# A change to a kernel

A Trainium2 kernel in Tile. Each change is traced through the code before it is run; then its result is given, and at the end why.

## The reference

~~~python
import numpy as np
import jax
import jax.numpy as jnp
def _softmax(x, axis=-1):
    return jax.nn.softmax(x, axis=axis)
def _gelu(x):
    return jax.nn.gelu(x, approximate=True)
def _silu(x):
    return jax.nn.silu(x)
def _sigmoid(x):
    return jax.nn.sigmoid(x)
def _layernorm(x, axis=-1, eps=1e-05):
    m = jnp.mean(x, axis=axis, keepdims=True)
    v = jnp.var(x, axis=axis, keepdims=True)
    return (x - m) / jnp.sqrt(v + eps)
def _scatter_add(tgt, idx, src, axis=0):
    return tgt.at[idx].add(src)
def _segment_sum(src, seg, n):
    return jax.ops.segment_sum(src, seg, n)
kernel_name = 'mk_adaln_ffn_d1_seqx_r4_a64aa8'
def setup_inputs(seed: int=0):
    np.random.seed(seed)
    _w = jnp.asarray
    def _rec_inputs():
        import jax
        import jax.numpy as jnp
        _rk = jax.random.key(seed)
        x = -0.000125 + 0.9999 * jax.random.normal(jax.random.fold_in(_rk, 1), (8, 256, 1024), jnp.float32)
        _lenS = 256 - jax.random.randint(jax.random.fold_in(_rk, 7), (8,), 0, max(1, 256 // 4) + 1, jnp.int32)
        _lenS2 = 256 - jax.random.randint(jax.random.fold_in(_rk, 8), (8,), 0, max(1, 256 // 4) + 1, jnp.int32)
        itok_B_3_7 = jax.random.randint(jax.random.fold_in(_rk, 11), (8,), 3, 8, jnp.int32)
        return (x, itok_B_3_7)
    x, itok_B_3_7 = _rec_inputs()
    def _L0_cond_setup():
        import jax, jax.numpy as jnp
        import numpy as np
        MAX_LORAS, OUT, IN = (8, 1024, 1024)
        B, S = (4, 512)
        key = jax.random.key(seed)
        k1, k2, k3 = jax.random.split(key, 3)
        x = jax.random.normal(k1, (B, S, IN), dtype=jnp.float32)
        weight = jax.random.normal(k2, (MAX_LORAS, OUT, IN), dtype=jnp.float32) * 0.02
        adapter_ids = jax.random.randint(k3, (B,), 0, MAX_LORAS, dtype=jnp.int32)
        return {'x': x, 'weight': weight, 'adapter_ids': adapter_ids}
    _L0_cond_all = _L0_cond_setup()
    _L0_cond_in = {k: v for k, v in _L0_cond_all.items() if k in ('weight',)}
    del _L0_cond_all
    def _L0_ffn_setup():
        import jax, jax.numpy as jnp
        import numpy as np
        HIDDEN = 1024
        MOE_INTER = 256
        SHARED_INTER = 1024
        NUM_EXPERTS = 16
        TOP_K = 2
        def _moe_forward(x, gate_w, w_gate_up, w_down, shared_w_gate_up, shared_w_down):
            orig_shape = x.shape
            x2 = x.reshape(-1, orig_shape[-1])
            gu_s = x2 @ shared_w_gate_up.T
            g_s, u_s = jnp.split(gu_s, 2, axis=-1)
            shared_out = jax.nn.silu(g_s) * u_s @ shared_w_down.T
            logits = x2 @ gate_w.T
            probs = jax.nn.softmax(logits, axis=-1)
            topk_vals, topk_idx = jax.lax.top_k(probs, TOP_K)
            topk_vals = topk_vals / jnp.sum(topk_vals, axis=-1, keepdims=True)
            combine = jnp.sum(jax.nn.one_hot(topk_idx, NUM_EXPERTS, dtype=x2.dtype) * topk_vals[..., None], axis=1)
            gu = jnp.einsum('th,eih->eti', x2, w_gate_up)
            g, u = jnp.split(gu, 2, axis=-1)
            act = jax.nn.silu(g) * u
            out_e = jnp.einsum('eti,ehi->eth', act, w_down)
            moe_out = jnp.einsum('eth,te->th', out_e, combine)
            return (moe_out + shared_out).reshape(orig_shape)
        key = jax.random.key(seed)
        ks = jax.random.split(key, 6)
        s = 0.02
        hidden_states = jax.random.normal(ks[0], (2, 512, HIDDEN), dtype=jnp.float32)
        gate_w = jax.random.normal(ks[1], (NUM_EXPERTS, HIDDEN), dtype=jnp.float32) * s
        w_gate_up = jax.random.normal(ks[2], (NUM_EXPERTS, 2 * MOE_INTER, HIDDEN), dtype=jnp.float32) * s
        w_down = jax.random.normal(ks[3], (NUM_EXPERTS, HIDDEN, MOE_INTER), dtype=jnp.float32) * s
        shared_w_gate_up = jax.random.normal(ks[4], (2 * SHARED_INTER, HIDDEN), dtype=jnp.float32) * s
        shared_w_down = jax.random.normal(ks[5], (HIDDEN, SHARED_INTER), dtype=jnp.float32) * s
        return {'hidden_states': hidden_states, 'gate_w': gate_w, 'w_gate_up': w_gate_up, 'w_down': w_down, 'shared_w_gate_up': shared_w_gate_up, 'shared_w_down': shared_w_down}
    _L0_ffn_all = _L0_ffn_setup()
    _L0_ffn_in = {k: v for k, v in _L0_ffn_all.items() if k in ('gate_w', 'w_gate_up', 'w_down', 'shared_w_gate_up', 'shared_w_down')}
    del _L0_ffn_all
    return {'x': x, 'itok_B_3_7': itok_B_3_7, 'L0_cond_weight': _L0_cond_in['weight'], 'L0_ffn_gate_w': _L0_ffn_in['gate_w'], 'L0_ffn_w_gate_up': _L0_ffn_in['w_gate_up'], 'L0_ffn_w_down': _L0_ffn_in['w_down'], 'L0_ffn_shared_w_gate_up': _L0_ffn_in['shared_w_gate_up'], 'L0_ffn_shared_w_down': _L0_ffn_in['shared_w_down']}
def reference(x, itok_B_3_7, L0_cond_weight, L0_ffn_gate_w, L0_ffn_w_gate_up, L0_ffn_w_down, L0_ffn_shared_w_gate_up, L0_ffn_shared_w_down):
    import jax
    import jax.numpy as jnp
    def _L0_cond_ref(x, weight, adapter_ids):
        import jax, jax.numpy as jnp
        import numpy as np
        MAX_LORAS, OUT, IN = (8, 1024, 1024)
        B, S = (4, 512)
        w = weight[adapter_ids]
        return jnp.einsum('bsi,boi->bso', x, w)
    def _L0_ffn_ref(hidden_states, gate_w, w_gate_up, w_down, shared_w_gate_up, shared_w_down):
        import jax, jax.numpy as jnp
        import numpy as np
        HIDDEN = 1024
        MOE_INTER = 256
        SHARED_INTER = 1024
        NUM_EXPERTS = 16
        TOP_K = 2
        def _moe_forward(x, gate_w, w_gate_up, w_down, shared_w_gate_up, shared_w_down):
            orig_shape = x.shape
            x2 = x.reshape(-1, orig_shape[-1])
            gu_s = x2 @ shared_w_gate_up.T
            g_s, u_s = jnp.split(gu_s, 2, axis=-1)
            shared_out = jax.nn.silu(g_s) * u_s @ shared_w_down.T
            logits = x2 @ gate_w.T
            probs = jax.nn.softmax(logits, axis=-1)
            topk_vals, topk_idx = jax.lax.top_k(probs, TOP_K)
            topk_vals = topk_vals / jnp.sum(topk_vals, axis=-1, keepdims=True)
            combine = jnp.sum(jax.nn.one_hot(topk_idx, NUM_EXPERTS, dtype=x2.dtype) * topk_vals[..., None], axis=1)
            gu = jnp.einsum('th,eih->eti', x2, w_gate_up)
            g, u = jnp.split(gu, 2, axis=-1)
            act = jax.nn.silu(g) * u
            out_e = jnp.einsum('eti,ehi->eth', act, w_down)
            moe_out = jnp.einsum('eth,te->th', out_e, combine)
            return (moe_out + shared_out).reshape(orig_shape)
        return _moe_forward(hidden_states, gate_w, w_gate_up, w_down, shared_w_gate_up, shared_w_down)
    x = x + _L0_ffn_ref(_L0_cond_ref(x, L0_cond_weight, itok_B_3_7), L0_ffn_gate_w, L0_ffn_w_gate_up, L0_ffn_w_down, L0_ffn_shared_w_gate_up, L0_ffn_shared_w_down)
    return x
_drawn_inputs = setup_inputs
def setup_inputs(seed=0):
    import zlib
    import numpy as np
    out = dict(_drawn_inputs(seed))
    spreads = {}
    factors = {'L0_ffn_gate_w': 2.98, 'L0_ffn_w_gate_up': 2.81, 'L0_ffn_w_down': 2.802}
    for name, (base, spread) in spreads.items():
        noise = np.random.default_rng([zlib.crc32(name.encode()), seed]).standard_normal(out[name].shape)
        drawn = base * np.exp(spread * noise) if base else spread * noise
        out[name] = jnp.asarray(drawn.astype(out[name].dtype))
    for name, factor in factors.items():
        out[name] = (out[name] * factor).astype(out[name].dtype)
    return out
~~~

## The kernel

This version passes the check below. Parts that the changes do not touch are left out, as marked.

~~~python
from contextlib import ExitStack, nullcontext
import concourse.bass as bass
import concourse.tile as tile
from concourse import mybir
from concourse.bass import ds
from concourse.masks import make_identity, make_upper_triangular
from concourse._compat import with_exitstack
F32 = mybir.dt.float32
FR = mybir.dt.float32r
BF = mybir.dt.bfloat16
I32 = mybir.dt.int32
AF = mybir.ActivationFunctionType
ALU = mybir.AluOpType
AX = mybir.AxisListType
P = 128
B, S, H = 8, 256, 1024
T = B * S
E, I, SI = 16, 256, 1024
NA = 8
NC = H // P
GN = 4
GT = T // GN
NB = GT // P
CAPS = (304, 296, 288, 288, 280, 280, 272, 272, 264, 264, 264, 256, 256, 256, 256, 256)
CAP = max(CAPS)
MAIN = 2 * P
ENTRIES = -(-CAP // 32) * 32
SLOTS = -(-(T + CAP) // ENTRIES) * ENTRIES
ROWS = [-(-cap // 32) * 32 for cap in CAPS]
ROW0 = [sum(ROWS[:n]) for n in range(E + 1)]
ZROW = ROW0[E]
PAD = 4 * T
@with_exitstack
def adapter_moe_kernel(ctx: ExitStack, tc: tile.TileContext, xT, x, itok, wc, gate, wgu, wd, sgu, sd, out):
    nc = tc.nc
    def pool(name, bufs, side="left"):
        p = tc.tile_pool(name=name, bufs=bufs, side=side, reuse_waits="tile")
        return p, p.__enter__()
    def close(*ps):
        for p in ps:
            p[0].__exit__(None, None, None)
    rpad = pool("rpad", 1, "right")
    rpad[1].tile([P, 120], F32, tag="rpad", name="rpad")
    cpool = ctx.enter_context(tc.tile_pool(name="cpool", bufs=1))
    wst = ctx.enter_context(tc.tile_pool(name="wst", bufs=4))
    whl = ctx.enter_context(tc.tile_pool(name="whl", bufs=5))
    ttp = ctx.enter_context(tc.tile_pool(name="ttp", bufs=1))
    mid = ctx.enter_context(tc.tile_pool(name="mid", bufs=2))
    sml = ctx.enter_context(tc.tile_pool(name="sml", bufs=2))
    lpad = ctx.enter_context(tc.tile_pool(name="lpad", bufs=1))
    lpad.tile([P, 48], F32, tag="lpad", name="lpad")
    pacc = ctx.enter_context(tc.tile_pool(name="pacc", bufs=1, space=bass.MemoryType.PSUM))
    psm = ctx.enter_context(tc.tile_pool(name="psm", bufs=1, space=bass.MemoryType.PSUM))
    dram = ctx.enter_context(tc.tile_pool(name="dram", bufs=1, space=bass.MemoryType.DRAM))
    y_d = dram.tile([T // P + 1, 4, P, 256], F32, tag="y_d", name="y_d")
    comb_d = dram.tile([T + P, E], F32, tag="comb_d", name="comb_d")
    tab_d = dram.tile([E * SLOTS, 2], I32, tag="tab_d", name="tab_d")
    os_d = dram.tile([ZROW + 16, H], F32, tag="os_d", name="os_d")
    xs_d = dram.tile([T, H], F32, tag="xs_d", name="xs_d")
    ss_d = dram.tile([4, 4, P, 1024], F32, tag="ss_d", name="ss_d")
    banks = [pacc.tile([P, 512], F32, tag=f"acc{k}", name=f"acc{k}") for k in range(7)]
    turn = [0]
    def bank():
        turn[0] += 1
        return banks[turn[0] % 7]
    last_cast, last_split, last_load = [None], [None], [None]
    in_order = [True]
    def split(hi, lo, src):
        last_cast[0] = nc.scalar.copy(hi, src).ins
        last_split[0] = nc.vector.tensor_tensor(lo, src, hi.bitcast(F32), op=ALU.subtract).ins
        return last_split[0]
    def held(*works):
        with tc.issue_after(last_split[0]):
            for work in works:
                work()
    last_product = [None]
    homes, loads, last_gather, marks = [whl], [0], [None], []
    between = []
    def load_first(xsrc, wsrc, staged):
        pieces = []
        for src, (stage, tag) in ((xsrc, staged), (wsrc, (wst, "wst"))):
            st = stage.tile([P, 1024], F32, tag=tag, name="st")
            loads[0] += 1
            pieces.append((src, st, homes[loads[0] % len(homes)].tile([P, 2, 1024], FR, tag="whl", name="hl")))
# ... lines 85 to 91 left out
    def load_w(src, staged=(wst, "wst")):
        st = staged[0].tile([P, 1024], F32, tag=staged[1], name="st")
        loads[0] += 1
        hl = homes[loads[0] % len(homes)].tile([P, 2, 1024], FR, tag="whl", name="hl")
        with tc.issue_after(last_load[0].ins) if in_order[0] else nullcontext():
            last_load[0] = nc.sync.dma_start(st, src)
        end = split(hl[:, 0, :], hl[:, 1, :], st)
        work = between.pop(0) if between else None
        if work:
            with tc.issue_after(end):
                work()
        return hl
    def after_loads(work):
        def later():
            with tc.issue_after(last_load[0].ins):
                work()
        return later
    def mm3(ps, lhs, rhs, first, last):
        nc.tensor.matmul(ps, lhs[0], rhs[0], start=first, stop=False)
        nc.tensor.matmul(ps, lhs[0], rhs[1], start=False, stop=False)
        last_product[0] = nc.tensor.matmul(ps, lhs[1], rhs[0], start=False, stop=last).ins
    cpool.tile([P, 96], F32, tag="cpad", name="cpad")
    gpk = cpool.tile([P, NC * 2 * E + P + 80], FR, tag="gpk", name="gpk")
    tri = cpool.tile([P, P], BF, tag="tri", name="tri")
    ones = cpool.tile([P, P], BF, tag="ones", name="ones")
    it_sb = cpool.tile([1, B], I32, tag="it_sb", name="it_sb")
    last_load[0] = nc.sync.dma_start(it_sb, itok)
    nc.gpsimd.memset(ones, 1.0)
    warm = psm.tile([P, 4, P], F32, tag="sm", name="warm")
    for k in range(16):
        nc.tensor.matmul(warm, ones, ones[:, :].rearrange("p (o n) -> p o n", o=1).to_broadcast([P, 4, P]), start=True, stop=True)
    cpool.tile([P, 80], F32, tag="cpad1", name="cpad1")
    ident = cpool.tile([P, 2 * E], F32, tag="ident", name="ident")
    tid = [cpool.tile([P, T // P, 2], I32, tag=f"tid{r}", name=f"tid{r}") for r in range(2)]
    rev = cpool.tile([P, NB, E], F32, tag="rev", name="rev")
    caps = cpool.tile([P, E], F32, tag="caps", name="caps")
    row0 = cpool.tile([P, E], F32, tag="row0", name="row0")
    oneh = [cpool.tile([P, T // P, E], BF, tag=f"oneh{r}", name=f"oneh{r}") for r in range(2)]
    ranks = [cpool.tile([P, T // P], F32, tag=f"ranks{r}", name=f"ranks{r}") for r in range(2)]
    places = [cpool.tile([P, T // P], I32, tag=f"places{r}", name=f"places{r}") for r in range(2)]
    s1i = cpool.tile([P, T // P], I32, tag="s1i", name="s1i")
    s2i = cpool.tile([P, T // P], I32, tag="s2i", name="s2i")
    c1, c2 = (t[:, :, 1:2].bitcast(F32).rearrange("p a o -> p (a o)") for t in tid)
    seg = cpool.tile([P, 1], F32, tag="seg", name="seg")
    msum = cpool.tile([P, E], BF, tag="msum", name="msum")
    cw = cpool.tile([P, 2, E], F32, tag="cw", name="cw")
    cwt = cpool.tile([P, ENTRIES // 32, 32], F32, tag="cwt", name="cwt")
    ix = cpool.tile([P, E, 10], I32, tag="ix", name="ix")
    def constants(ring):
# ... lines 141 to 143 left out
        tri_f = ring.tile([P, 1024], F32, tag="op", name="tri_f")
# ... lines 145 to 149 left out
        rt = ring.tile([P, 1024], I32, tag="op", name="rt")
# ... lines 151 to 160 left out
    def tables(ring):
        gst = ring.tile([P, 1024], F32, tag="op", name="gst")
        gv.append(gst[:, : NC * E].rearrange("p (c e) -> p c e", c=NC))
        nc.sync.dma_start(gv[0], gate)
        ti = ring.tile([P, 1024], I32, tag="op", name="ti")
        tw = ti[:, : 2 * E * SLOTS // P].rearrange("p (f o) -> p f o", o=2)
        nc.gpsimd.memset(tw[:, :, 0], PAD)
        nc.gpsimd.memset(tw[:, :, 1], 0)
        nc.sync.dma_start(tab_d.rearrange("(p f) o -> p f o", p=P), tw)
    def gate_operands():
        gs = gpk[:, : NC * 2 * E].rearrange("p (c l e) -> p l c e", c=NC, l=2)
        split(gs[:, 0], gs[:, 1], gv[0])
    def zeros(ys):
        zr = ys.tile([P, 1024], F32, tag="yr", name="zr")
        nc.gpsimd.memset(zr, 0.0)
        nc.gpsimd.dma_start(y_d[T // P].rearrange("a p f -> p a f"), zr[:, :].rearrange("p (a f) -> p a f", a=4))
        nc.gpsimd.dma_start(comb_d[T : T + P, :], zr[:, :E])
        nc.gpsimd.dma_start(os_d[ZROW : ZROW + 16, :], zr[:16, :])
    def transpose_to(dst, r, nt):
        nc.vector.transpose(
            dst.rearrange("p b (t i) -> p t b i", t=nt),
            r[:, : nt * 256].rearrange("p (t b j) -> p t b j", t=nt, b=NC),
        )
    tt = ttp.tile([P, 2, 1024], F32, tag="tt", name="tt")
    side = [0]
    def transposed(r, nt):
        side[0] ^= 1
        tv = tt[:, side[0], : NC * 32 * nt].rearrange("p (b n) -> p b n", b=NC)
        transpose_to(tv, r, nt)
        return tv
    def transpose_rows(yt, r, nt, n, off):
        tv = transposed(r, nt)
        split(yt[:, 0, :, off : off + n], yt[:, 1, :, off : off + n], tv[:, :, :n])
    def cond(b, rows, staged=(wst, "wst")):
        aid = []
        def weights(k):
            if not aid:
                aid.append(nc.values_load(it_sb[0:1, b : b + 1], engines=(mybir.EngineType.SP,), min_val=0, max_val=NA - 1))
            return wc[ds(aid[0], 1), k].rearrange("a p f -> p (a f)")
        if b == 0:
            x0, w0 = load_first(lambda: xT[b, :, 0, :], lambda: weights(0), staged)
            xt = [x0]
        else:
            xt, w0 = [load_w(xT[b, :, 0, :], staged)], None
        yrow = [rows.tile([P, 1024], F32, tag="yrow", name=f"yrow{k}") for k in range(2)]
        for h in range(2):
            ps = [bank() for k in range(2)]
            for q in range(4):
                if h == 0 and q == 2:
                    xt.append(load_w(xT[b, :, 1, :], staged))
                w = w0 if w0 and h == q == 0 else load_w(weights(h * 4 + q))
                for k in range(2):
# ... lines 213 to 226 left out
    def route_part(lp, n0, get, n, chunks=range(NC)):
        for c in chunks:
            for l in range(2):
                nc.tensor.matmul(
                    lp[:, n0 : n0 + n],
                    gpk[:, c * 2 * E : c * 2 * E + P],
                    get(c)[l],
                    start=(c == 0 and l == 0),
                    stop=(c == NC - 1 and l == 1),
                )
    def route(g, lp):
        ls = mid.tile([P, 512], F32, tag="mid", name="ls")
        nc.scalar.copy(ls[: 2 * E, :], lp[: 2 * E, :])
        lt = psm.tile([P, NB, 2 * E], F32, tag="sm", name="lt")
        for k in range(NB):
            nc.tensor.transpose(lt[:, k, :], ls[: 2 * E, k * P : (k + 1) * P], ident[: 2 * E, :])
        def t3(name):
            return sml.tile([P, NB, E], F32, tag=name, name=name, bufs=1)
        def t2(name, dt=F32):
            return sml.tile([P, NB], dt, tag=name, name=name, bufs=1)
        def bc(a):
            return a[:, :].rearrange("p (n o) -> p n o", o=1).to_broadcast([P, NB, E])
# ... lines 249 to 252 left out
        v.tensor_tensor(lg, lt[:, :, 0:E], lg, op=ALU.add)
        mx, sm, rs = t2("mx"), t2("sm_"), t2("rs")
        v.tensor_reduce(mx, lg, axis=AX.X, op=ALU.max)
        v.tensor_tensor(lg, lg, bc(mx), op=ALU.subtract)
        nc.scalar.activation(pr, lg, AF.Exp)
        v.tensor_reduce(sm, pr, axis=AX.X, op=ALU.add)
        v.reciprocal(rs, sm)
        v.tensor_tensor(pr, pr, bc(rs), op=ALU.mult)
        m, kk = [t2("m1"), t2("m2")], [t2("k1"), t2("k2")]
        for r in range(2):
# ... lines 263 to 280 left out
        mk = sml.tile([P, NB, E], BF, tag="mk", name="mk", bufs=1)
        v.tensor_tensor(mk, oh[0], oh[1], op=ALU.add)
        rk = psm.tile([P, NB, E], F32, tag="sm", name="rk")
# ... lines 284 to 312 left out
    def scatter(g):
        with tc.issue_after(last_rows[0]):
            scatter_now(g)
    def scatter_now(g):
        for r in range(2):
            for tb in range(g * NB, (g + 1) * NB):
                i = nc.gpsimd.indirect_dma_start(
                    out=tab_d[:, :],
                    out_offset=bass.IndirectOffsetOnAxis(ap=places[r][:, tb : tb + 1], axis=0),
                    in_=tid[r][:, tb, :],
                    in_offset=None,
                ).ins
                for j in marks:
                    tc.declare_no_dep(i, j, reason="different places")
                marks.append(i)
    last_rows = [None]
    def y_block(tb, ys):
        r = ys.tile([P, 1024], F32, tag="yr", name="yr")
        last_rows[0] = nc.gpsimd.dma_start(r, y_d[tb].rearrange("a (i t) f -> (a i) (t f)", t=4)).ins
        return r
    def operand_half(ring, src, k):
        op = ring.tile([P, 2, 2, 512], FR, tag="op", name="op")
        split(op[:, 0], op[:, 1], src[:, 2 * k : 2 * k + 2, :])
        return op
    def operand(ring, src):
        return [operand_half(ring, src, k) for k in range(2)]
    def chunk(ops, c):
        return [ops[c // 2][:, l, c % 2, :] for l in range(2)]
    lps = {}
    def half_works(g, k, src):
        t = []
        def operands():
            for q in range(2):
                rb = whl.tile([P, 2, 4, 2 * P], FR, tag="whl", name="rb")
                split(rb[:, 0], rb[:, 1], src[:, 4 * q : 4 * q + 4, :])
                t.append(rb)
        def products():
            if k == 0:
                lps[g] = logits()
            with tc.issue_after(last_product[0]):
                route_part(lps[g], k * 2 * P, lambda c: [t[c // 4][:, l, c % 4, :] for l in range(2)], 2 * P)
        return operands, products
    def half_steps(g, k, src):
        t = []
        def operands():
            t.append(whl.tile([P, 2, 4, 2 * P], FR, tag="whl", name="rb"))
            q = len(t) - 1
            split(t[q][:, 0], t[q][:, 1], src[:, 4 * q : 4 * q + 4, :])
        def products():
            q = len(t) - 1
            if k == q == 0:
                lps[g] = logits()
            with tc.issue_after(last_product[0]):
                route_part(lps[g], k * 2 * P, lambda c: [t[q][:, l, c % 4, :] for l in range(2)], 2 * P, range(4 * q, 4 * q + 4))
        return operands, both(products, operands), products
    def choices(g):
        return lambda: route(g, lps[g])
    def batch_rows(b, ys, dst):
        def work(r, k):
            return lambda: transpose_to(dst[:, :, k * P : (k + 1) * P], r, 4)
        return [work(y_block(2 * b + k, ys), k) for k in range(2)]
    def logits():
        return psm.tile([P, GT], F32, tag="sm", name="lp")
    def both(*works):
        def work():
            for w in works:
                w()
        return work
    class Up:
        def __init__(self, first, raw, X, S, G, ring, ys, g0):
            self.t1 = self.t4 = None
            self.first, self.raw, self.X, self.S, self.G, self.ring, self.ys, self.g0 = first, raw, X, S, G, ring, ys, g0
            if first:
                s, at = ([a[:, 2 * k : 2 * k + 2, :].rearrange("p a n -> p (a n)") for k in range(a.shape[1] // 2)] for a in (S, self.half(0, 0)))
                self.spare = [s, s, s[2:] + at, [s[3]] + at + [None]]
        def rows(self, n):
            for k in range(2):
                for work in batch_rows((self.g0 + n) * 2 + k, self.ys, self.place(n, k)):
                    work()
        def place(self, n, k):
            return self.raw[n][:, :, k * 2 * P : (k + 1) * 2 * P]
        def half(self, k, n):
            return self.raw[n][:, 4 * k : 4 * k + 4, :]
        def begin(self):
            both(*self.begin_work())()
        def begin_work(self):
            self.b11, self.b21 = [], []
            return [lambda t=t, r=r, k=k: t.append(operand_half(self.ring, self.half(r, 0), k)) for r, t in enumerate((self.b11, self.b21)) for k in range(2)]
        def sums_work(self):
            def work(a, b, c):
                return lambda: nc.vector.tensor_tensor(a, b, c, op=ALU.subtract)
            works = []
            for k in range(2):
                q = slice(2 * k, 2 * k + 2)
                b11, b12, b21, b22 = (self.half(r, n)[:, q, :] for r, n in ((0, 0), (0, 1), (1, 0), (1, 1)))
                t = self.S[:, q, :]
                works += [work(b12, b12, b11), work(t, b22, b12), work(b21, b21, t), work(b11, t, b11)]
            return [works[k] for k in (0, 4, 1, 2, 3, 5, 6, 7)]
        def sums_operands(self):
            self.t2 = operand(self.ring, self.S[:, 0:4, :])
            self.t3 = operand(self.ring, self.half(0, 0))
        def sums(self):
            for work in self.sums_work():
                work()
            self.sums_operands()
        def product(self, ps, w, m, ops, first):
            for c in range(4):
                lhs = [w[:, l, (4 * m + c) * P : (4 * m + c + 1) * P] for l in range(2)]
                rhs = chunk(ops, c)
                for i, (x, y) in enumerate(((0, 0), (0, 1), (1, 0))):
                    last_product[0] = nc.tensor.matmul(ps, lhs[x], rhs[y], start=(first and c == 0 and i == 0), stop=(c == 3 and i == 2), skip_group_check=True).ins
        def sums_fetch(self, u):
            a = self.spare[u]
            if a[3] is None:
                a[3] = wst.tile([P, 1024], F32, tag="wst", name="a22")
            for st, src in zip(a, ((0, 0), (1, 0), (0, 1), (1, 1))):
                nc.sync.dma_start(st, sgu[src[0], src[1], u])
        def sums_weights(self, u):
            a11, a21, a12, a22 = self.spare[u]
            def sum_to(i, a, b, c, op=ALU.subtract):
                nc.vector.tensor_tensor(a, b, c, op=op)
                nc.gpsimd.dma_start(ss_d[i, u], a)
            def one():
                sum_to(2, a11, a11, a21)
                sum_to(0, a21, a21, a22, ALU.add)
            def two():
                sum_to(1, a22, a22, a11)
                sum_to(3, a12, a12, a22)
            return one, two
        def sum_operand(self, st):
            hl = whl.tile([P, 2, 1024], FR, tag="whl", name="shl")
            split(hl[:, 0, :], hl[:, 1, :], st)
            return hl
        def stage_a(self, u):
            w1, w2 = load_w(sgu[0, 0, u]), load_w(sgu[0, 1, u])
            ps = [bank() for m in range(2)]
            for m in range(2):
                self.product(ps[m], w1, m, self.b11, True)
                nc.scalar.copy(self.X[:, 2 * u + m, :], ps[m])
            for m in range(2):
                self.product(ps[m], w2, m, self.b21, False)
                nc.scalar.activation(self.G[:, 2 * u + m, :], ps[m], AF.Silu)
        def seeded(self, u):
            ps = [bank() for m in range(2)]
            with tc.issue_after(last_cast[0]):
                for m in range(2):
                    nc.scalar.copy(ps[m], self.X[:, 2 * u + m, :])
            return ps
        def stage_b(self, u, made=False):
            if made:
                w1, w2 = (self.sum_operand(self.spare[u][k]) for k in (3, 0))
            else:
                w1, w2 = load_w(ss_d[1, u]), load_w(ss_d[2, u])
            ps = self.seeded(u)
            for m in range(2):
                self.product(ps[m], w1, m, self.t2, False)
                nc.scalar.copy(self.S[:, 2 * u + m, :], ps[m])
            for m in range(2):
                self.product(ps[m], w2, m, self.t3, False)
                nc.scalar.copy(self.X[:, 2 * u + m, :], ps[m])
        def operand_work(self, name, k, n):
            t = []
            setattr(self, name, t)
            return [lambda q=q: t.append(operand_half(self.ring, self.half(k, n), q)) for q in range(2)]
        def stage_c(self, u):
            if u == 0 and not self.t4:
                self.t4 = operand(self.ring, self.half(1, 0))
            w = load_w(sgu[1, 1, u])
            ps = self.seeded(u)
            for m in range(2):
                f = 2 * u + m
                self.product(ps[m], w, m, self.t4, False)
                nc.vector.tensor_tensor(self.G[:, f, :], self.G[:, f, :], ps[m], op=ALU.mult)
# ... lines 486 to 501 left out
        def end_d(self):
            u, ps, w = self.open
            for m in range(2):
                f = 2 * u + m
                self.product(ps[m], w, m, self.b22, False)
                nc.vector.tensor_tensor(self.S[:, f, :], ps[m], self.S[:, f, :], op=ALU.add)
                nc.scalar.activation(self.S[:, f, :], self.S[:, f, :], AF.Silu)
                nc.vector.tensor_tensor(self.S[:, f, :], self.S[:, f, :], self.X[:, f, :], op=ALU.mult)
    last_sum = [None]
    def down_quarter(ring, h, q):
        t = ring.tile([P, 2, 2, 512], FR, tag="op", name="ht")
        split(t[:, 0], t[:, 1], h[:, 2 * q : 2 * q + 2, :])
        return t
    def down_rows(g, ys, queue):
        acc = []
        def work():
            acc.extend(ys.tile([P, 1024], F32, tag=t, name="acc") for t in ("yr", "yrow") * 2)
            with tc.issue_after(last_load[0].ins if queue is nc.sync else last_cast[0]):
                for k in range(NB):
                    queue.dma_start(acc[k], x[g * GT + k * P : g * GT + (k + 1) * P, :])
        return acc, work
    def shared_down(g, h, ring, acc, dst):
        ht = None
        ts = [slice(g * GT + k * P, g * GT + (k + 1) * P) for k in range(NB)]
        for n in range(2):
            ps = [bank() for k in range(NB)]
            hs = slice(n * 512, (n + 1) * 512)
            if ht is None:
                ht = [down_quarter(ring, h, q) for q in range(4)]
            for q in range(4):
                w = load_w(sd[n, q])
                for k in range(NB):
                    for ci in range(2):
                        c = 2 * q + ci
                        mm3(
                            ps[k],
                            [ht[q][:, l, ci, k * P : (k + 1) * P] for l in range(2)],
                            [w[:, l, ci * 512 : (ci + 1) * 512] for l in range(2)],
                            c == 0,
                            c == NC - 1,
                        )
            for k in range(NB):
                last_sum[0] = nc.vector.tensor_tensor(acc[k][:, hs], ps[k], acc[k][:, hs], op=ALU.add).ins
                nc.sync.dma_start(dst[ts[k], hs], acc[k][:, hs])
    class DownPair:
        def __init__(self, h, raw):
            self.h = [[h[n][:, 4 * k : 4 * k + 4, :] for k in range(2)] for n in range(2)]
            self.r = [raw[n][:, 4 * k : 4 * k + 4, :] for n in range(2) for k in range(2)]
        def flat(self, k, t):
            return self.r[k][:, 2 * t : 2 * t + 2, :].rearrange("p a n -> p (a n)")
        def weights(self, k, n):
            return [load_w(sd[n, 2 * k + t]) for t in range(2)]
        def loaded(self, k, n, t):
            st = wst.tile([P, 1024], F32, tag="wst", name="st")
            with tc.issue_after(last_load[0].ins):
                last_load[0] = nc.sync.dma_start(st, sd[n, 2 * k + t])
            return st
        def fetch(self):
            for t in range(2):
                nc.sync.dma_start(self.flat(0, t), sd[0, t])
                nc.sync.dma_start(self.flat(1, t), sd[1, 2 + t])
        def t1(self, t):
            nc.vector.tensor_tensor(self.flat(0, t), self.loaded(0, 1, t), self.flat(0, t), op=ALU.subtract)
        def t2(self, t):
            nc.vector.tensor_tensor(self.flat(1, t), self.flat(1, t), self.flat(0, t), op=ALU.subtract)
        def s3(self, t):
            q = slice(2 * t, 2 * t + 2)
            nc.vector.tensor_tensor(self.r[2][:, q, :], self.h[0][0][:, q, :], self.h[1][0][:, q, :], op=ALU.subtract)
        def s12(self, t):
            q = slice(2 * t, 2 * t + 2)
            (a11, a12), (a21, a22) = self.h
            nc.vector.tensor_tensor(a21[:, q, :], a21[:, q, :], a22[:, q, :], op=ALU.add)
            nc.vector.tensor_tensor(self.r[3][:, q, :], a21[:, q, :], a11[:, q, :], op=ALU.subtract)
        def work(self, f):
            return [lambda t=t: f(t) for t in range(2)]
        def product(self, ps, ops, ws, first):
            for t in range(2):
                for k in range(NB):
# ... lines 580 to 591 left out
        def run(self, g, ring, acc, dst):
            (a11, a12), (a21, a22) = self.h
            r = self.r
            def made(st):
                hl = whl.tile([P, 2, 1024], FR, tag="whl", name="shl")
                split(hl[:, 0, :], hl[:, 1, :], st)
                return hl
            def banks4():
                return [bank() for k in range(NB)]
            def copies(to, ps):
                for k in range(NB):
                    nc.scalar.copy(to[:, k, :], ps[k])
            def add(n, m, a):
                hs = slice(m * 512, m * 512 + 512)
                for k in range(NB):
                    nc.vector.tensor_tensor(acc[n][k][:, hs], a[k], acc[n][k][:, hs], op=ALU.add)
            def store(n, m, queue):
                hs = slice(m * 512, m * 512 + 512)
                for k in range(NB):
                    r0 = (g + n) * GT + k * P
                    queue.dma_start(dst[r0 : r0 + P, hs], acc[n][k][:, hs])
            ps = banks4()
            self.product(ps, operand(ring, a11), self.weights(0, 0), True)
# ... lines 615 to 632 left out
            for t in range(2):
                x, y = self.loaded(1, 1, t), self.loaded(0, 1, t)
                held(lambda: nc.vector.tensor_tensor(x, x, y, op=ALU.subtract))
                w.append(made(x))
            self.product(ps, s3, w, False)
            copies(r[2], ps)
            ops = operand(ring, a22)
            w = []
            for t in range(2):
                x = self.loaded(1, 0, t)
                held(lambda: nc.vector.tensor_tensor(x, x, self.flat(1, t), op=ALU.subtract))
                w.append(made(x))
            self.product(ps, ops, w, False)
            s1 = operand(ring, a21)
# ... lines 647 to 660 left out
    def combine(pool, tbs, base):
        acc = [pool.tile([P, 1024], F32, tag="ca", name="ca") for tb in tbs]
        for a, tb in zip(acc, tbs):
            nc.gpsimd.dma_start(a, base[tb * P : (tb + 1) * P, :])
        for si in (s1i, s2i):
            for a, tb in zip(acc, tbs):
                nc.gpsimd.indirect_dma_start(
                    out=a,
# ... lines 669 to 674 left out
    def gather_rows(pg, ix, t0, nt):
        if nt == 4:
            r = pg.tile([P, 1024], F32, tag="yg", bufs=4, name="yg")
        else:
            r = pg.tile([P, 512], F32, tag="yl", name="yl", bufs=1)
# ... lines 680 to 687 left out
    def expert_id(n):
        return nc.values_load(order[0:1, n : n + 1], engines=(mybir.EngineType.SP,), min_val=0, max_val=E - 1)
    def up_psum(e, fi, yt, n):
        pp = []
        for j in range(2):
            w = load_w(wgu[ds(e, 1), 2 * j + fi].rearrange("a p f -> p (a f)"))
            ps = bank()
            for c in range(NC):
                mm3(
                    ps[:, :n],
                    [w[:, l, c * P : (c + 1) * P] for l in range(2)],
                    [yt[:, l, c, :n] for l in range(2)],
                    c == 0,
                    c == NC - 1,
                )
            pp.append(ps)
        s = mid.tile([P, 512], F32, tag="mid", name="s")
        nc.scalar.activation(s[:, :n], pp[0][:, :n], AF.Silu)
        nc.vector.tensor_tensor(s[:, :n], s[:, :n], pp[1][:, :n], op=ALU.mult)
        return s
    def load_wd(e):
        return [load_w(wd[ds(e, 1), fi].rearrange("a p f -> p (a f)")) for fi in range(2)]
    def expert_up(pg, n, yt):
        m = CAPS[n]
        at = pg.tile([P, 4 * CAP + 64], FR, tag="at", name="at", bufs=2)
        at = at[:, : 4 * m].rearrange("p (l f n) -> p l f n", l=2, f=2)
        e = expert_id(n)
        for fi in range(2):
            s = up_psum(e, fi, yt, m)
            split(at[:, 0, fi, :], at[:, 1, fi, :], s[:, :m])
        return at
    def expert_down(po, at, w, off, c=1.0):
        o = po.tile([P, 1024], F32, tag="o", bufs=3, name="o")
        for h in range(2):
            ps = bank()
            for fi in range(2):
                mm3(
                    ps,
                    [at[:, l, fi, off : off + P] for l in range(2)],
                    [w[fi][:, l, h * 512 : (h + 1) * 512] for l in range(2)],
                    fi == 0,
# ... lines 729 to 736 left out
        return o
    def expert_down_columns(n, at, w):
        m, rows, nt = CAPS[n], ROWS[n], ROWS[n] // 32
        ot, o = (r[:, :, :].rearrange("p c n -> p (c n)") for r in raw)
        ot = ot[:, : 8 * rows].rearrange("p (b t i) -> p b t i", b=8, i=32)
        o = o[:, : nt * 256].rearrange("p (t f) -> p t f", t=nt)
        for b in range(8):
            ps = bank()
            for fi in range(2):
                mm3(
                    ps[:, :m],
                    [w[fi][:, l, b * P : (b + 1) * P] for l in range(2)],
                    [at[:, l, fi, :] for l in range(2)],
                    fi == 0,
                    fi == 1,
# ... lines 752 to 755 left out
        def scaled(ts, end):
            def work():
                with tc.issue_after(last_cast[0]):
                    for t in range(nt)[ts]:
                        nc.scalar.activation(o[:, t], o[:, t], AF.Copy, scale=cwt[:, t, n : n + 1])
                if end:
                    store()
            return work
        def store():
            for a in range(4):
                nc.sync.dma_start(
                    os_d[ROW0[n] : ROW0[n] + rows, 256 * a : 256 * a + 256].rearrange("(t i) f -> i t f", i=32),
                    o[32 * a : 32 * a + 32],
                )
        between[:] = [None, None, None, scaled(slice(0, 3), False), scaled(slice(3, 6), False), scaled(slice(6, nt), True)]
    def segments(ix, ib):
        for a in range(4):
            nc.gpsimd.tensor_scalar(ix[32 * a : 32 * a + 32], ib, float(P * a), None, op0=ALU.add)
    def entries(pool, column):
        cr = pool.tile([P, ENTRIES, 2], F32, tag="cr", name="cr", bufs=1)
        ib = pool.tile([P, ENTRIES // 32, 32], F32, tag="ib", name="ib", bufs=1)
# ... lines 777 to 782 left out
        def places():
            nc.vector.transpose(ib, cr[:, :, 0].rearrange("p (t i) -> p t i", i=32))
            nc.vector.tensor_scalar(ix, ib.rearrange("p t n -> p n t")[:, :E, :].bitcast(I32), seg[:, 0:1], None, op0=ALU.add)
        def weights():
            nc.vector.transpose(cwt, cr[:, :, 1].rearrange("p (t i) -> p t i", i=32))
            ct = psm.tile([P, 2, E], F32, tag="sm", name="ct")
            with tc.issue_after(last_product[0]):
                for j in range(2):
                    nc.tensor.transpose(ct[:, j, :], cr[:E, j * P : (j + 1) * P, 1], ident[:E, :E])
            nc.vector.tensor_copy(cw, ct)
        return places, weights
    def expert_rows(pg, n):
        last = CAPS[n] - MAIN
        blocks = [(0, 4, P), (4, 4, P)] + ([(8, -(-last // 32), last)] if last else [])
        return [(gather_rows(pg, ix[:, n, :], t0, k), k, m) for t0, k, m in blocks]
    def expert_yt_work(where, rs):
        yt = where.tile([P, 2, NC, CAP], FR, tag="yte", name="yte", bufs=1)
        return yt, [lambda j=j, q=q: transpose_rows(yt, *q, j * P) for j, q in enumerate(rs)]
    def expert_yt(where, rs):
        yt, works = expert_yt_work(where, rs)
        for work in works:
            work()
        return yt
    def expert_out(po, n, at):
        w = load_wd(expert_id(n))
        if CAPS[n] > MAIN:
            expert_down_columns(n, at, w)
            return
        for j in range(2):
            (nc.gpsimd if n > 13 else nc.sync).dma_start(os_d[ROW0[n] + j * P : ROW0[n] + (j + 1) * P, :], expert_down(po, at, w, j * P, cw[:, j, n : n + 1]))
    pr = pool("pr", 1)
    raw = [pr[1].tile([P, NC, GT], F32, tag=f"raw{n}", name=f"raw{n}") for n in range(2)]
    px = pool("px", 1)
    X = px[1].tile([P, SI // P, GT], F32, tag="X", name="X")
# ... lines 817 to 819 left out
    G, S_ = (pg[1].tile([P, SI // P, GT], F32, tag=t, name=t) for t in ("G", "S"))
    py = pool("py", 2, "right")
# ... lines 822 to 825 left out
    def fetch_rows(b, dst):
        def work():
            rows[b] = batch_rows(b, ys, dst)
        return work
    def turned(b, k):
        return lambda: rows[b][k]()
    cond(0, ys, early)
    in_order[0] = False
    fetch_rows(0, up.place(0, 0))()
    held(lambda: constants(ring))
    cond(1, ys, early)
    between[:] = [turned(0, 0), None, both(turned(0, 1), fetch_rows(1, up.place(0, 1))), after_loads(lambda: tables(ring)), None, None, None, None, gate_operands]
    cond(2, ys)
    op = up.begin_work()
    between[:] = [turned(1, 0), None, both(turned(1, 1), fetch_rows(2, up.place(1, 0))), None, op[0], None, op[1], op[2], None, op[3]]
    cond(3, ys)
    after_loads(lambda: up.sums_fetch(0))()
    def first_choices():
        lp = logits()
        route_part(lp, 0, lambda c: chunk(up.b11 if c < 4 else up.b21, c % 4), GT)
        route(0, lp)
    h0, h1 = half_works(1, 0, up.place(1, 0)), half_works(1, 1, up.place(1, 1))
    ws = up.sums_weights(0)
    between[:] = [first_choices, both(turned(2, 0), turned(2, 1), fetch_rows(3, up.place(1, 1)))]
    up.stage_a(0)
    between[:] = [both(ws[0], h0[0]), both(ws[1], h0[1])]
    up.stage_a(1)
    after_loads(lambda: up.sums_fetch(1))()
    between[:] = [turned(3, 0), both(turned(3, 1), h1[0])]
    up.stage_a(2)
    zeros(ys)
    ws = up.sums_weights(1)
    w = up.sums_work()
    between[:] = [both(h1[1], ws[0]), both(ws[1], *w[:2])]
    up.stage_a(3)
    between[:] = [None] + w[2:4] + [None] + w[4:6] + [None] + w[6:8]
# ... lines 862 to 867 left out
    up.stage_b(0)
    after_loads(lambda: up.sums_fetch(2))()
    ws = up.sums_weights(2)
    between[:] = [ws[0], turned(4, 0)]
    up.stage_b(1)
    between[:] = [ws[1], turned(4, 1)]
    cond(5, ys)
    after_loads(lambda: up.sums_fetch(3))()
    between[:] = [h0[0]]
    up.stage_b(2)
# ... lines 878 to 898 left out
    up.stage_c(2)
    between[:] = [both(h0[1], *t1)]
    up.stage_c(3)
    between[:] = [h0[2]]
    up.stage_d(0)
    up.stage_d(1)
    between[:] = [turned(7, 0), both(turned(7, 1), h1[0])]
    up.stage_d(2)
    between[:] = [h1[1], both(h1[2], choices(3))]
    up.stage_d(3)
    scatter(3)
    close(px, pr)
    cp = psm.tile([P, E], F32, tag="sm", name="cp")
    nc.tensor.matmul(cp, ones, msum, start=True, stop=True)
    v = nc.vector
    def once(name, shape, dt=F32):
        return cpool.tile(shape, dt, tag=name, name=name)
    def by_row(a):
        return a.rearrange("p (a o) -> p a o", o=1).to_broadcast([P, E, E])
    def by_col(a):
        return a.rearrange("p (o a) -> p o a", o=1).to_broadcast([P, E, E])
    rev1 = rev[:, 0, :]
    cnt, pos, sq = once("cnt", [P, E]), once("pos", [P, E]), mid.tile([P, 2 * E, E], F32, tag="mid", name="sq")[:, :E, :]
# ... lines 922 to 950 left out
    for r, si in enumerate((s1i, s2i)):
# ... lines 952 to 954 left out
        v.tensor_tensor(lim, ranks[r], lim, op=ALU.is_lt)
        v.tensor_tensor(sq, oneh[r], by_col(pos[:, :]), op=ALU.mult)
        v.tensor_reduce(row, sq, axis=AX.X, op=ALU.add)
        v.tensor_tensor(row, row, ranks[r], op=ALU.add)
        v.tensor_tensor(row, row, lim, op=ALU.mult)
        v.tensor_scalar(si, row, float(ZROW), None, op0=ALU.add)
    pa = pool("pa", 1)
    pe = pool("pe", 1)
    places_of, weights_of = entries(pe[1], column)
    r0, rs = [], []
    def first_rows():
        places_of()
        r0.extend(expert_rows(pa[1], 0))
        rs.extend(expert_rows(pa[1], 1))
    def first_turned(j):
        def work():
            if not r0[3:]:
                r0.append(expert_yt_work(pa[1], r0[:3]))
            r0[3][1][j]()
        return work
    acc, x_rows = down_rows(0, ys, nc.sync)
    between[:] = [x_rows]
    shared_down(0, G, ring, acc, xs_d)
    acc, x_rows = down_rows(1, ys, nc.scalar)
    between[:] = [None, None, first_rows, x_rows, weights_of, first_turned(0), first_turned(1), first_turned(2)]
    shared_down(1, S_, ring, acc, xs_d)
    yt = r0[3][0]
    close(py, pg, po, pe)
    pr = pool("pr2", 1, "right")
    raw = [pr[1].tile([P, NC, GT], F32, tag=f"raw{n}", name=f"raw{n}") for n in range(2)]
    py = pool("py1", 1, "right")
    pw = pool("pw", 2, "right")
    pb = pool("pb", 1, "right")
    homes[:] = [whl] * 5 + [pw[1]] * 2
    with tc.issue_after(last_sum[0]):
        nxt = expert_yt(py[1], rs)
    up = Up(False, raw, None, None, None, None, None, 2)
    blocks = {}
    def block_rows(k, r):
        def work():
            nc.gpsimd.dma_start(r, y_d[2 * NB + k].rearrange("a (i t) f -> (a i) (t f)", t=4))
            blocks[k] = r
        return work
    def block(k):
        return lambda: transpose_to(up.place(k // 4, k // 2 % 2)[:, :, k % 2 * P : (k % 2 + 1) * P], blocks[k], 4)
    def spare():
        return pa[1].tile([P, 1024], F32, tag="yg", bufs=4, name="yr")
    at = expert_up(pb[1], 0, yt)
    for n in range(E):
        if n + 2 < E:
            rs = expert_rows(pa[1], n + 2)
        prev = at
        if n == 13:
            with tc.issue_after(last_gather[0].ins):
                for k in range(2):
                    block_rows(k, spare())()
            between[:] = [None, None, block(0), None, block(1)]
        if n == 14:
            for k in range(4):
                block_rows(k + 2, spare() if k < 2 else tt[:, k % 2, :])()
            between[:] = [None, None, block(2), block(3), both(block(4), block_rows(6, tt[:, 0, :])), both(block(5), block_rows(7, tt[:, 1, :]))]
        if n + 1 < E:
            at = expert_up(pb[1], n + 1, nxt)
        if n + 1 == E:
            close(pa)
            po = pool("po2", 4)
            ring = up.ring = po[1]
            op = up.begin_work()
            between[:] = [both(op[0], op[1]), op[2]]
        expert_out(pb[1], n, prev)
        if n + 2 < E:
            nxt = expert_yt((py if n % 2 else pa)[1], rs)
    homes[:] = [whl]
    close(pb, pw, py)
    px = pool("px2", 1)
    X = px[1].tile([P, SI // P, GT], F32, tag="X", name="X")
    pg = pool("pg2", 1, "right")
    G, S_ = (pg[1].tile([P, SI // P, GT], F32, tag=t, name=t) for t in ("G", "S"))
    pc = pool("pc", 4, "right")
    up.X, up.S, up.G = X, S_, G
    def fetch_block(k):
        acc, r1 = (pc[1].tile([P, 1024], F32, tag="ca", name="ca") for i in range(2))
        rows = acc, r1, tt[:, k % 2, :]
        for r, si in zip(rows[1:], (s1i, s2i)):
            nc.gpsimd.indirect_dma_start(
                out=r, out_offset=None, in_=os_d[:, :], in_offset=bass.IndirectOffsetOnAxis(ap=si[:, k : k + 1], axis=0)
            )
        nc.gpsimd.dma_start(acc, xs_d[k * P : (k + 1) * P, :])
        parts[k] = rows
    parts = {}
    def add_block(k):
        def work():
            acc, r1, r2 = parts[k]
            nc.vector.tensor_tensor(r1, r1, r2, op=ALU.add)
            nc.vector.tensor_tensor(acc, acc, r1, op=ALU.add)
            nc.gpsimd.dma_start(out[k * P : (k + 1) * P, :], acc)
            if k + 2 < 2 * NB:
                fetch_block(k + 2)
        return work
    between[:] = [op[3], block(6)]
    up.stage_a(0)
    fetch_block(0)
    w = up.sums_work()
    between[:] = [both(block(7), lambda: fetch_block(1), w[0]), w[1]]
    up.stage_a(1)
    between[:] = w[2:4]
    up.stage_a(2)
    between[:] = [both(*w[4:6]), add_block(0)]
    up.stage_a(3)
    held(*w[6:])
# ... lines 1065 to 1075 left out
    w1, w2 = down.work(down.t1), down.work(down.t2)
    between[:] = [both(add_block(6), w1[0])]
    up.stage_c(3)
    held(w1[1])
# ... lines 1080 to 1089 left out
    close(pd, pc, pg, pr, po)
    pa = pool("pa2", 1)
    def rest(n, i):
        e = expert_id(n)
        base = e * SLOTS + i * P + CAPS[n]
        ixr = sml.tile([P, 1], I32, tag="ixr", name="ixr", bufs=1)
        ibr = sml.tile([32, 4], I32, tag="ibr", name="ibr", bufs=1)
        ixs = sml.tile([P, 4], I32, tag="ixs", name="ixs", bufs=1)
# ... lines 1098 to 1100 left out
        tf = sml.tile([P, 1], F32, tag="tf", name="tf", bufs=1)
        tk = sml.tile([P, 1], I32, tag="tk", name="tk", bufs=1)
# ... lines 1103 to 1105 left out
        tq = sml.tile([P, 1], F32, tag="tq_", name="tq_", bufs=1)
        nc.vector.scalar_tensor_tensor(tq, tf, -4.0 * P, ixr[:, 0:1], op0=ALU.mult, op1=ALU.add)
        ti = sml.tile([P, 1], F32, tag="ti_", name="ti_", bufs=1)
# ... lines 1109 to 1114 left out
        yt = pa[1].tile([P, 2, NC, P], FR, tag="ytr", name="ytr")
        transpose_rows(yt, gather_rows(pa[1], ixs, 0, 4), 4, P, 0)
        at = pa[1].tile([P, 2, 2, P], FR, tag="at", name="atr")
        for fi in range(2):
            s = up_psum(e, fi, yt, P)
            split(at[:, 0, fi, :], at[:, 1, fi, :], s[:, :P])
        o = expert_down(pa[1], at, load_wd(e), 0)
        cx = sml.tile([P, E], F32, tag="cx", name="cx")
        nc.gpsimd.indirect_dma_start(
            out=cx, out_offset=None, in_=comb_d[:, :], in_offset=bass.IndirectOffsetOnAxis(ap=tk[:, 0:1], axis=0)
        )
        cv = sml.tile([P, 1], F32, tag="cv", name="cv", bufs=1)
        nc.vector.tensor_tensor(cx, cx, perm[:, n, :], op=ALU.mult)
        nc.vector.tensor_reduce(cv, cx, axis=AX.X, op=ALU.add)
        r = pa[1].tile([P, 1024], F32, tag="rr", name="rr")
# ... lines 1130 to 1139 left out
    with tc.If(some > 0):
        for n in range(E):
            nb = nc.values_load(nbi[0:1, n : n + 1], min_val=0, max_val=(T - CAPS[n] + P - 1) // P)
            with tc.For_i(0, nb) as i:
                rest(n, i)
    close(pa, rpad)
_OUT = (T, H)
def kernel(x, itok_B_3_7, L0_cond_weight, L0_ffn_gate_w, L0_ffn_w_gate_up, L0_ffn_w_down, L0_ffn_shared_w_gate_up, L0_ffn_shared_w_down):
# ... lines 1148 to 1163 left out
    args = [nc.dram_tensor(n, a.shape, mybir.dt.from_np(a.dtype), kind="ExternalInput").ap() for n, a in arrays.items()]
    o = nc.dram_tensor("out", _OUT, F32, kind="ExternalOutput").ap()
# ... lines 1166 to 1170 left out
~~~

## The check

Each version is built for the chip and then run in the instruction-level simulator with its race detector on. The run must end, and the outputs must be finite and agree with the reference within bounds. A version can fail by a data race, a semaphore race, a deadlock, NaN or inf, wrong values, a read of memory that it has not written, or a refusal by the build. The simulator fills memory that was never written with NaN and refuses most reads of bytes that still belong to an earlier tile. Tile gives a tile its slot at its first write; tiles of one tag take their slots in the order in which the code first writes them, while other ready work may be reordered; a deadlock over slots is found when the kernel is built.

## Change 1, to the kernel above

~~~diff
--- before.py
+++ after.py
@@ -24,6 +24,7 @@
 CAPS = (304, 296, 288, 288, 280, 280, 272, 272, 264, 264, 264, 256, 256, 256, 256, 256)
 CAP = max(CAPS)
 MAIN = 2 * P
+SEQ = (11, 0, 1, 12, 2, 3, 4, 5, 6, 7, 8, 9, 10, 13, 14, 15)
 ENTRIES = -(-CAP // 32) * 32
 SLOTS = -(-(T + CAP) // ENTRIES) * ENTRIES
 ROWS = [-(-cap // 32) * 32 for cap in CAPS]
@@ -964,21 +965,17 @@
     r0, rs = [], []
     def first_rows():
         places_of()
-        r0.extend(expert_rows(pa[1], 0))
-        rs.extend(expert_rows(pa[1], 1))
+        r0.extend(expert_yt_work(pa[1], expert_rows(pa[1], SEQ[0])))
+        rs.extend(expert_rows(pa[1], SEQ[1]))
     def first_turned(j):
-        def work():
-            if not r0[3:]:
-                r0.append(expert_yt_work(pa[1], r0[:3]))
-            r0[3][1][j]()
-        return work
+        return lambda: r0[1][j]()
     acc, x_rows = down_rows(0, ys, nc.sync)
     between[:] = [x_rows]
     shared_down(0, G, ring, acc, xs_d)
     acc, x_rows = down_rows(1, ys, nc.scalar)
-    between[:] = [None, None, first_rows, x_rows, weights_of, first_turned(0), first_turned(1), first_turned(2)]
+    between[:] = [None, None, first_rows, x_rows, weights_of, None, first_turned(0), first_turned(1)]
     shared_down(1, S_, ring, acc, xs_d)
-    yt = r0[3][0]
+    yt = r0[0]
     close(py, pg, po, pe)
     pr = pool("pr2", 1, "right")
     raw = [pr[1].tile([P, NC, GT], F32, tag=f"raw{n}", name=f"raw{n}") for n in range(2)]
@@ -999,29 +996,30 @@
         return lambda: transpose_to(up.place(k // 4, k // 2 % 2)[:, :, k % 2 * P : (k % 2 + 1) * P], blocks[k], 4)
     def spare():
         return pa[1].tile([P, 1024], F32, tag="yg", bufs=4, name="yr")
-    at = expert_up(pb[1], 0, yt)
+    at = expert_up(pb[1], SEQ[0], yt)
     for n in range(E):
         if n + 2 < E:
-            rs = expert_rows(pa[1], n + 2)
+            rs = expert_rows(pa[1], SEQ[n + 2])
         prev = at
         if n == 13:
             with tc.issue_after(last_gather[0].ins):
                 for k in range(2):
                     block_rows(k, spare())()
-            between[:] = [None, None, block(0), None, block(1)]
+            works = [None, None, block(0), None, block(1), None]
+            between[:] = [both(*(w for w in ws if w)) for ws in zip(works, between or [None] * 6)]
         if n == 14:
             for k in range(4):
                 block_rows(k + 2, spare() if k < 2 else tt[:, k % 2, :])()
             between[:] = [None, None, block(2), block(3), both(block(4), block_rows(6, tt[:, 0, :])), both(block(5), block_rows(7, tt[:, 1, :]))]
         if n + 1 < E:
-            at = expert_up(pb[1], n + 1, nxt)
+            at = expert_up(pb[1], SEQ[n + 1], nxt)
         if n + 1 == E:
             close(pa)
             po = pool("po2", 4)
             ring = up.ring = po[1]
             op = up.begin_work()
             between[:] = [both(op[0], op[1]), op[2]]
-        expert_out(pb[1], n, prev)
+        expert_out(pb[1], SEQ[n], prev)
         if n + 2 < E:
             nxt = expert_yt((py if n % 2 else pa)[1], rs)
     homes[:] = [whl]
~~~

### Trace

1. The hunks in order.
 - `SEQ` is added: a permutation of 0..15 that puts experts 11 and 12 (cap 256) at positions 0 and 3, and expert 10 at position 12.
 - `first_rows` now builds `r0` as `[yt, works]` for `SEQ[0]`. It touches pool `pa`, tags `yg`, `yl` and `yte`. `first_turned(j)` now indexes `r0[1]`.
 - The `between` list of `shared_down(1, ...)` loses `first_turned(2)` and gains a `None`.
 - `yt = r0[0]` follows.
 - In the expert loop, `expert_up`, `expert_rows` and `expert_out` take `SEQ[...]`.
 - At n == 13 the block works are merged with whatever `between` still holds. This touches `raw[0]`, `raw[1]`, `cwt` and `os_d`.

2. Is `SEQ` a permutation? Its entries are 11,0,1,12,2,3,4,5,6,7,8,9,10,13,14,15: sixteen values, each of 0..15 once. `os_d` rows are addressed by `ROW0[n]` with the expert position n, and `ix`, `cw`, `cwt` and `expert_id` by the same n. Every row block is therefore still written once, with its own expert's weights.

3. Does `r0` hold what is read? `expert_rows(pa[1], 11)` has `last = 256 - 256 = 0`, so it yields two blocks (t0 0 and 4, 128 columns each). `expert_yt_work` returns `yt` and a list of two lambdas, and `extend` on that tuple gives `r0[0]` = the tile and `r0[1]` = the list. Indices 0 and 1 exist, and no `first_turned(2)` is left. `shared_down` calls `load_w` 2*4 = 8 times and the list has 8 entries, so positions 6 and 7 are popped before `yt = r0[0]` is used. `first_rows`, at position 2, runs before both.

4. Are all columns of `yt` that are read written? The works write offsets 0 and 128, 128 wide. `expert_up(pb[1], 11, yt)` uses m = 256 and reads `yt[:, l, c, :256]`, exactly the written columns. Expert 0 now goes through `nxt` in `py` with three blocks, the last 304 - 256 = 48 wide at offset 256, which makes 304 columns. `expert_yt` makes a new tile for each expert, and its blocks always cover that expert's cap.

5. Can the `yg` (4) or `yl` (1) slots block? The first gathers are 11: two `yg`; 0: two `yg` and one `yl`. That is four and one, which fits without any release. At n = 0, `expert_rows(SEQ[2] = 1)` needs two `yg` and the `yl`. The first two `yg` are released by `first_turned(0)` and `first_turned(1)`, and the `yl` by the transposes of `nxt`, written before the loop. At n = 3, rs is for `SEQ[5]` = 3 and the previous rs was turned at the end of n = 2. At n = 13 rs is for expert 15, two `yg`, followed by two spares, which fills four. At n = 14 two more spares need two of these slots, and all their readers are written in n = 13: block(0), block(1) and the turning of expert 15's rows at its end. No release comes later in the code than its waiter.

6. `expert_out(pb[1], 11, ...)` at n = 0 takes the row branch, since `CAPS[11] > MAIN` is false. It reads `cw[:, j, 11:12]`. Who writes `cw` first? `weights_of`, position 4 of the `between` list, ends with `nc.vector.tensor_copy(cw, ct)` over all 16 columns. That is earlier in the code, and Tile tracks the dependence. The read is far earlier than its old place at n = 11 but still behind its writer. The stores go on `nc.sync`, as 11 > 13 is false; experts 14 and 15 keep gpsimd.

7. Space and the `o` tag in `pb`: the same tag with 3 slots, in the same open pools (`pr2`, `py1`, `pw`, `pb`, `pa`), only first written earlier. No new bytes are asked for. An older tile under those bytes has all its accesses earlier in the code, so the wait can be met.

8. Follow `between` through the loop. A column expert leaves six entries: three `None`, then `scaled`, `scaled`, `scaled` with store. The next trip pops four in `expert_up` (fi by j) and two in `load_wd`, so six. `load_wd` comes before `expert_down_columns` reassigns the list. n = 0: expert 11 sets nothing. n = 1: expert 0 sets six. n = 2: all six are popped, then expert 1 sets six. n = 3: popped through `expert_up(SEQ[4])` and expert 12's `load_wd`, and nothing is set. n = 4: empty, then expert 2 sets. n = 12: expert 10 sets six. None is lost.

9. n = 13: the list is six long and `works` is six long, so the zip drops nothing. Entries: 0 and 1 are empty `both()`; 2 is block(0); 3 is `scaled(0:3)`; 4 is block(1) and `scaled(3:6)`; 5 is the last `scaled`, with store. The comprehension's `w` and `ws` stay local, and the inner generator is consumed by `both(*...)` at once. An empty `both` traces no instruction. The pops in n = 13 are four from `expert_up(14)` and two from expert 13's `load_wd`: six, so the assignment at n == 14 discards nothing.

10. Do block(0) and block(1) overwrite what the scaling still needs? `ot, o = (... for r in raw)` puts `ot` in `raw[0]` and `o` in `raw[1]`. `block(k)` writes `up.place(k // 4, ...)`, so k = 0 and 1 go to `raw[0]`. Of `raw`, the scaling and the store read only `o`, in `raw[1]`. The lines that move `ot` into `o` are partly left out, but they were written at n = 12, before the blocks, and Tile orders a later write behind those reads. The name `raw` is the `pr2` pair in both `Up` and `expert_down_columns`.

11. When is `raw[1]` overwritten? block(4) at n = 14, position 4, after the store at n = 13, position 5. The store is a DMA on `nc.sync` reading `o`; its completion is what the transpose must wait for, and Tile emits that wait. No cycle: the store needs only the scaling behind `last_cast`, which is earlier work.

12. Column tails: caps such as 304 give 320 rows, and how columns 304..319 are filled is left out. The column experts still run in the order 0..10 on the same `raw`, and the seven `banks` were filled 512 wide by `shared_down`. Expert 11 ahead of them writes 256-wide products and full 512-wide `expert_down` products, all finite, so it takes away no earlier contents.

13. Other counts: total `load_w` calls are unchanged, so the rotation over `homes` (five `whl`, two `pw`) is the same. The `yte` alternation between `pa` and `py` goes by n and is unchanged. The `rest` loop uses expert position, not trip.

14. Weighing: no step ended in a failure. The riskiest new access is block(0) and block(1) beside expert 10's pending scaling, closed by `ot` being `raw[0]` and `o` being `raw[1]`, together with the six-for-six pops. Residual risk lies in the unprinted lines. The forecast is that the version passes.

Verdict before the run: it passes the check (chance of passing: 88 in 100).

### Result

The version passed the check. It also gave the right result on a Trainium2 chip.

## Why change 1 passed

A near version produced NaN or inf:

~~~text
NonfiniteError: os_d_92 has 8192 nan elements, 6.25% of the runs that the gather moves
~~~

From that version to this one:

~~~diff
--- before.py
+++ after.py
@@ -1006,5 +1006,6 @@
                 for k in range(2):
                     block_rows(k, spare())()
-            between[:] = [None, None, block(0), None, block(1)]
+            works = [None, None, block(0), None, block(1), None]
+            between[:] = [both(*(w for w in ws if w)) for ws in zip(works, between or [None] * 6)]
         if n == 14:
             for k in range(4):
~~~

The weakest point is the refill of `between` at `n == 13`. `SEQ` puts expert 10 at position 12. Its cap is 264, above `MAIN` (256), so `expert_out` takes the column branch and leaves three `scaled` works in `between`; the last calls `store()`, the only printed write of that expert's `os_d` rows. They are due to be popped by the six `load_w` calls of trip 13. The line `between[:] = [both(*(w for w in ws if w)) for ws in zip(works, between or [None] * 6)]` keeps them beside `block(0)` and `block(1)`.

The near version assigned a fresh list there, so all three works vanished and the `os_d` rows were never stored. Its message fits: 8192 NaN elements are 8 rows of 1024, and 6.25% implies 131072 elements, one gather of 128 rows. That these are expert 10's rows is likely; the message names only `os_d_92`.

In the kernel before the change, position 12 held expert 12, cap 256, which queues nothing, so the plain assignment lost nothing. `block(0)` and `block(1)` write `raw[0]` while the works read `o` in `raw[1]`, so merging is safe. The deciding rule comes from the code: slice assignment discards closures that have not yet been called.

The trace in hindsight. Steps 8 and 9 decided it: six entries set at n = 12, six pops in trip 13, a zip of six with six; step 10 adds that the blocks and the scaling use different `raw` tiles. Steps 7 and 12 leaned on left-out parts of `expert_down` and `expert_down_columns`, and step 10 on unprinted lines that move `ot` into `o`. The pass settles, for the check and for the chip run, the doubts over slots, the earlier `cw` read and the column tails.

To carry over. When experts are reordered around a shared list of deferred closures, check at each assignment to that list which entries the previous trip left, and whether one of them holds the only store of rows gathered later.
